# A change to a kernel

A Trainium2 kernel in raw Bass. Each change is traced through the code before it is run; then its result is given, and at the end why.

## The inputs

The reference program's inputs, by name, type and shape:

~~~text
x: float32 [16, 56, 256]
ctx_1024: float32 [16, 1500, 128]
mask_BxS2_bf1: bool [16, 1500]
L0_xattn_Wq: float32 [256, 2048]
L0_xattn_Wk: float32 [128, 1024]
L0_xattn_Wv: float32 [128, 1024]
L0_xattn_Wo: float32 [2048, 256]
L0_ffn_factors: float32 [8, 256, 256]
L0_ffn_bias: float32 [256]
L1_xattn_Wq: float32 [256, 2048]
L1_xattn_Wk: float32 [128, 2048]
L1_xattn_Wv: float32 [128, 2048]
L1_xattn_Wo: float32 [2048, 256]
L1_xattn_gq: float32 [128]
L1_xattn_gk: float32 [128]
L1_ffn_w_router: float32 [256, 16]
L1_ffn_we1: float32 [16, 256, 128]
L1_ffn_we3: float32 [16, 256, 128]
L1_ffn_we2: float32 [16, 128, 256]
L1_ffn_ws1: float32 [256, 512]
L1_ffn_ws3: float32 [256, 512]
L1_ffn_ws2: float32 [512, 256]
~~~

## The kernel

This version passes the check below. Parts that the changes do not touch are left out, as marked.

~~~python
import collections
import itertools
from collections import namedtuple
from contextlib import ExitStack
import concourse.bass as bass
from concourse import mybir
F32 = mybir.dt.float32
F32R = mybir.dt.float32r
BF16 = mybir.dt.bfloat16
U8 = mybir.dt.uint8
ALU = mybir.AluOpType
ACT = mybir.ActivationFunctionType
AX = mybir.AxisListType
B, QS, D = 16, 56, 256
S, C = 1500, 128
H, HD, G0 = 16, 128, 8
KT, NT = 125, 12
QW, HALF = H * QS, H * QS // 2
TT, NTT = 112, 8
KC = D // 128
RANK, E, HS = 8, 16, 512
# ... lines 22 to 30 left out
NPROD, NPROD_ACT, LAG_N, NLOW = 5, 2, 3, 4
# ... lines 32 to 35 left out
def plan():
    made = collections.Counter()
    def add(kind, b):
# ... lines 39 to 60 left out
def need(eng, sem, value):
    if isinstance(value, int) and value <= 0:
        return
    eng.wait_ge(sem, value)
def layer_norm_vector(dve, m, s):
    for j in range(NTT):
        dve.bn_stats(m.stats[:, j, :], m.x[:, j, :]).then_inc(s.ln_stats, 1)
    dve.wait_ge(s.ln_stats, NTT)
    for j in range(NTT):
        dve.bn_aggr(m.meanvar[:, j, :], m.stats[:, j, :]).then_inc(s.ln_aggr, 1)
    dve.wait_ge(s.ln_aggr, NTT)
    dve.tensor_scalar(m.vareps[:, :], m.meanvar[:, :, 1], LN_EPS, None, ALU.add).then_inc(s.ln_var, 1)
    dve.wait_ge(s.ln_std, 1)
    dve.reciprocal(m.rstd[:, :], m.std[:, :]).then_inc(s.ln_rstd, 1)
    dve.wait_ge(s.ln_rstd, 1)
    for j in range(NTT):
        dve.tensor_scalar(m.xn[:, j, :], m.x[:, j, :], m.meanvar[:, j, 0:1], m.rstd[:, j:j + 1],
                          ALU.subtract, ALU.mult).then_inc(s.xn, 1)
def layer_norm_scalar(act, m, s):
    act.wait_ge(s.ln_var, 1)
    act.activation(m.std[:, :], m.vareps[:, :], ACT.Sqrt).then_inc(s.ln_std, 1)
# ... lines 82 to 86 left out
PRE = [("fold", 0, i) for i in range(8)] + [("turn", half, kc) for half in range(2) for kc in range(KC)]
PRE += [("gram", 0, g) for g in range(NG)] + [("valid", 0, 0)] + [("q", 0, h) for h in range(H)]
for h in range(H):
# ... lines 90 to 92 left out
PRE_RING = [job for job in PRE if job[0] not in "MT"]
PRE_SIDE = [job for job in PRE if job[0] in "MT"]
NPRE = 5
def copied_by(job):
    kind, half, i = job
    return {"fold": "dve", "gram": "dve", "valid": "dve", "turn": "dve"}.get(kind) or ("dve" if half == 0 and i % 2 else "act")
def copied(job):
# ... lines 100 to 107 stand in the diff
        side = [ctx.enter_context(nc.psum_tensor(f"{tag}_side{i}", [128, 512], F32)) for i in range(3)]
        wqT = m.spare[:, :].rearrange("p (h d) -> p h d", d=D)
        wkT0 = m.land[:, 0:G0 * C].rearrange("p (g c) -> p g c", c=C)
        nat = m.spare[0:KT, 0:NT * C].rearrange("p (t c) -> p t c", c=C)
        xn_most = m.xq[0:TT, :, :].rearrange("p (j a) c -> p j (a c)", a=2)
        xn_rest = m.top[0:TT, 0:2 * D].rearrange("p (j d) -> p j d", d=D)
        xn = lambda j: xn_most[:, j, :] if j < 6 else xn_rest[:, j - 6, :]
        wkT1 = sb("wkT1", [HD, H, C], F32)
        fold_hi, fold_lo = sb("fold_hi", [128, H, KC, C], F32R), sb("fold_lo", [128, H, KC, C], F32R)
        xhi, xlo = sb("xhi", [128, KC, QW], F32R), sb("xlo", [128, KC, QW], F32R)
        stats, meanvar = sb("stats", [TT, NTT, 6], F32), sb("meanvar", [TT, NTT, 2], F32)
        vareps, std, rstd = sb("vareps", [TT, NTT], F32), sb("std", [TT, NTT], F32), sb("rstd", [TT, NTT], F32)
# ... lines 120 to 123 left out
        ld_wq = (s.ld_wq0, s.ld_wq1, s.ld_wq2, s.ld_wq3)
        bank_of = lambda job: bk[PRE_RING.index(job) % NPRE]
        side_of = lambda job: side[PRE_SIDE.index(job) % 3]
# ... lines 127 to 129 left out
        q_first = m.qs[:, 0, :, :].rearrange("p h q -> p (h q)")
        @block.sync
        def _(sp):
            sp.dma_start(wkT0[:, :, :], a.wkT0).then_inc(s.ld_w0, 16)
            sp.dma_start(wqT[:, 0:4, :], a.wqT0[:, 0:4, :]).then_inc(ld_wq[0], 16)
            sp.dma_start(m.x[:, :, :], a.x).then_inc(s.ld_x, 16)
            for i in range(1, 4):
                sp.dma_start(wqT[:, 4 * i:4 * i + 4, :], a.wqT0[:, 4 * i:4 * i + 4, :]).then_inc(ld_wq[i], 16)
            sp.dma_start(m.ident[:, :], a.ident).then_inc(s.ld_ident, 16)
            sp.dma_start(wkT1[:, :, :], a.wkT1).then_inc(s.ld_w1, 16)
            sp.dma_start(masku[:, :, :], a.mask_cols).then_inc(s.ld_mask, 16)
            sp.dma_start(m.row_of[:, :], a.row_of).then_inc(s.ld_const, 16)
            sp.wait_ge(s.ready, 8)
            sp.dma_start(m.land[:, :], a.ctxT[:, 0, :]).then_inc(s.ld_land, 16)
            sp.dma_start(nat[:, :, :], a.ctxN[0, :, :, :]).then_inc(s.ld_nat, 16)
            sp.wait_ge(s.ctx_lo, NLOW)
# ... lines 146 to 150 left out
        def _(act):
            def root(half):
                four = slice(4 * half, 4 * half + 4)
                act.wait_ge(s.ln_var, half + 1)
                act.activation(std[:, four], vareps[:, four], ACT.Sqrt).then_inc(s.ln_std, 1)
            for job in PRE_RING:
                kind, half, i = job
                bank, n = bank_of(job), PRE_RING.index(job) + 1
# ... lines 159 to 162 left out
                if job == ("q", 0, 6):
                    act.wait_ge(s.ld_land, 16)
                    act.activation(m.chi0[:, :], m.land[:, :], ACT.Copy).then_inc(s.ctx_hi, 1)
                if job == ("q", 1, 0):
                    act.wait_ge(s.on_act, copied(("q", 0, 14)))
                    act.wait_ge(s.on_dve, copied(("q", 0, 15)))
                    act.activation(m.qhi0[:, :], q_first, ACT.Copy).then_inc(s.q_hi, 1)
# ... lines 170 to 176 stand in the diff
                elif kind == "gram":
                    act.wait_ge(s.ready, n)
                    act.activation(m.norm_hi[:, 512 * i:512 * i + 512], bank[:, :], ACT.Copy).then_inc(s.g_hi, 1)
                elif kind == "turn":
                    act.wait_ge(s.ready, n)
                    act.activation(xhi[:, i, half_of(half)], bank[:, 0:HALF], ACT.Copy).then_inc(s.x_hi, 1)
                elif kind == "q" and copied_by(job) == "act":
                    act.wait_ge(s.ready, n)
                    act.activation(q_rows(half, i), bank[:, 0:HALF].rearrange("p (b q) -> p b q", q=QS), ACT.Copy).then_inc(s.on_act, 1)
        @block.gpsimd
        def _(pool):
            for i in range(NLOW):
                pool.wait_ge(s.ctx_hi, 1)
# ... lines 190 to 196 stand in the diff
                tiles = range(4 * half, 4 * half + 4)
                for j in tiles:
                    dve.bn_stats(stats[:, j, :], m.x[:, j, :]).then_inc(s.ln_stats, 1)
                for j in tiles:
                    dve.wait_ge(s.ln_stats, j + 1)
                    dve.bn_aggr(meanvar[:, j, :], stats[:, j, :]).then_inc(s.ln_aggr, 1)
                four = slice(4 * half, 4 * half + 4)
                dve.wait_ge(s.ln_aggr, 4 * half + 4)
                dve.tensor_scalar(vareps[:, four], meanvar[:, four, 1], LN_EPS, None, ALU.add).then_inc(s.ln_var, 1)
            def norm_rows(half):
                four = slice(4 * half, 4 * half + 4)
                dve.wait_ge(s.ln_std, half + 1)
                dve.reciprocal(rstd[:, four], std[:, four]).then_inc(s.ln_rstd, 1)
                dve.wait_ge(s.ln_rstd, half + 1)
                for j in range(4 * half, 4 * half + 4):
                    dve.tensor_scalar(xn(j), m.x[:, j, :], meanvar[:, j, 0:1], rstd[:, j:j + 1],
                                      ALU.subtract, ALU.mult).then_inc(s.xn, 1)
            def side_job(job):
                kind, half, i = job
                bank, n = side_of(job), PRE_SIDE.index(job)
                dve.wait_ge(s.side_pe, n + 1)
                if kind == "M":
                    t, cols = i // 2, half_of(i % 2)
                    bias = m.mask_bias[:, 0, t:t + 1]
                    if t == 0:
                        dve.wait_ge(s.const, 5)
                        dve.tensor_scalar(m.top[:, cols], bank[0:KT, 0:HALF], bias, None, ALU.add).then_inc(s.side_dve, 1)
                    else:
                        dve.wait_ge(s.side_dve, n - 1)
                        dve.scalar_tensor_tensor(m.top[:, cols], bank[0:KT, 0:HALF], bias, m.top[:, cols], ALU.add, ALU.max).then_inc(s.side_dve, 1)
                else:
                    turned = bank[0:TT, 0:4 * KT].rearrange("p (j k) -> p j k", k=KT)
                    dve.tensor_reduce(m.negmax[:, 4 * i:4 * i + 4], turned, AX.X, ALU.max, negate=True).then_inc(s.side_dve, 1)
            def make_shift():
                dve.wait_ge(s.side_dve, len(PRE_SIDE))
                dve.wait_ge(s.ld_ident, 16)
# ... lines 233 to 239 stand in the diff
            dve.memset(m.eps[:, :], RMS_EPS).then_inc(s.const, 1)
            for job in PRE:
                kind, half, i = job
                if kind in "MT":
                    side_job(job)
                    if job == PRE_SIDE[-1]:
                        make_shift()
                    continue
                bank, n = bank_of(job), PRE_RING.index(job) + 1
# ... lines 249 to 257 left out
                if job == ("gram", 0, 1):
                    dve.wait_ge(s.ld_mask, 16)
                    dve.tensor_scalar(m.mask_bias[:, :, :], masku[:, :, :], MASKED, -MASKED, ALU.mult, ALU.add).then_inc(s.const, 1)
                    dve.tensor_copy(maskf[:, :, :], masku[:, :, :]).then_inc(s.mcount, 1)
                    dve.wait_ge(s.mcount, 1)
                    dve.tensor_reduce(msum[:, :], maskf[:, :, :], AX.X, ALU.add).then_inc(s.mcount, 1)
                if copied_by(job) != "dve":
                    continue
                dve.wait_ge(s.ready, n)
                if kind == "fold":
                    dve.wait_ge(s.f_hi, i + 1)
                    dve.scalar_tensor_tensor(pair(fold_lo, i), bank[:, :], SCALE, pair(fold_hi, i).bitcast(F32),
                                             ALU.mult, ALU.subtract).then_inc(s.on_dve, 1)
                elif kind == "gram":
                    dve.wait_ge(s.g_hi, i + 1)
                    cols = slice(512 * i, 512 * i + 512)
                    dve.tensor_tensor(m.norm_lo[:, cols], bank[:, :], m.norm_hi[:, cols].bitcast(F32),
                                      ALU.subtract).then_inc(s.on_dve, 1)
                elif kind == "valid":
                    dve.tensor_scalar(m.valid[:, :], bank[:, 0:B], 1.0, None, ALU.min).then_inc(s.on_dve, 1)
                elif kind == "turn":
                    dve.wait_ge(s.x_hi, 2 * half + i + 1)
                    dve.tensor_tensor(xlo[:, i, half_of(half)], bank[:, 0:HALF], xhi[:, i, half_of(half)].bitcast(F32),
                                      ALU.subtract).then_inc(s.on_dve, 1)
                else:
                    dve.tensor_copy(q_rows(half, i), bank[:, 0:HALF].rearrange("p (b q) -> p b q", q=QS)).then_inc(s.on_dve, 1)
        @block.tensor
        def _(pe):
            def side_job(job):
# ... lines 287 to 289 left out
                if kind == "M":
                    if i == 0:
                        pe.wait_ge(s.ctx_hi, 1)
                        pe.wait_ge(s.q_hi, 1)
# ... lines 294 to 302 left out
            for job in PRE:
# ... lines 304 to 309 left out
                if n >= NPRE:
                    old = PRE_RING[n - NPRE]
                    pe.wait_ge(s.on_act if copied_by(old) == "act" else s.on_dve, copied(old))
                if kind == "fold":
                    pe.wait_ge(s.ld_w0, 16)
                    pe.wait_ge(ld_wq[i // 2], 16)
                    for c in range(4):
                        h, kc = 2 * i + c // 2, c % 2
# ... lines 318 to 350 left out
def first_attention(nc, m, a, tag, sem):
# ... lines 352 to 356 left out
    with ExitStack() as ctx:
        sb = lambda n, sh, dt: ctx.enter_context(nc.sbuf_tensor(f"{tag}_{n}", sh, dt))
# ... lines 359 to 362 left out
        nat = [m.spare[0:KT, 0:NT * C].rearrange("p (t c) -> p t c", c=C), sb("nat1", [KT, NT, C], F32)]
        xq = m.xq
# ... lines 365 to 369 left out
        shift = [m.shift0, sb("shift1", [TT, QW], F32R)]
# ... lines 371 to 418 left out
        def _(act):
# ... lines 420 to 443 left out
            def exp(b, t):
# ... lines 445 to 449 left out
                for i in range(2):
                    act.wait_ge(s.scores, 2 * (NT * b + t) + i + 1)
                    act.activation(P[t % NP][:, HALF * i:HALF * i + HALF], bank_of("S", t, i)[0:KT, 0:HALF], ACT.Exp,
                                   bias=m.mask_bias[:, b, t:t + 1]).then_inc(s.probs, 1)
# ... lines 454 to 477 left out
        def _(pool):
            def context_low(b, i):
                pool.wait_ge(s.ctx_hi, b)
                cols = slice(S // NLOW * i, S // NLOW * (i + 1))
# ... lines 482 to 489 left out
            def add(b, t):
# ... lines 491 to 514 left out
        def _(dve):
            def keep_max(n):
                b, t, half = JOBS[n].b, JOBS[n].i // 2, JOBS[n].i % 2
                cols = slice(HALF * half, HALF * half + HALF)
                bank = side[n % 3][0:KT, 0:HALF]
                bias = m.mask_bias[:, b, t:t + 1]
# ... lines 521 to 576 left out
            def invert(b):
                dve.wait_ge(s.den, b + 1)
                dve.reciprocal(m.inv[0:QBLK, :], bank_of("D", 0, 0)[0:QBLK, 0:TT]).then_inc(s.inv, 1)
# ... lines 580 to 584 left out
                    dve.tensor_tensor(o[:, half, :], bank_of("E", 0, half)[:, 0:HALF], o[:, half, :],
                                      ALU.mult).then_inc(s.o_done, 1)
# ... lines 587 to 606 left out
        def _(pe):
            def scores_half(b, t, half):
# ... lines 609 to 614 left out
                cols = slice(HALF * half, HALF * half + HALF)
# ... lines 616 to 620 left out
            def values_half(b, t, half):
# ... lines 622 to 626 left out
                cols = slice(HALF * half, HALF * half + HALF)
# ... lines 628 to 647 left out
            def side_job(n):
# ... lines 649 to 670 left out
                else:
                    t, g = (i // DVE_G, i % DVE_G) if kind == "N" else (i, DVE_G)
                    keys, cols = slice(KT * t, KT * t + KT), slice(512 * g, 512 * g + 512)
# ... lines 674 to 699 left out
def second_attention(nc, m, a, tag, sem):
# ... lines 701 to 704 left out
    with ExitStack() as ctx:
        sb = lambda n, sh, dt: ctx.enter_context(nc.sbuf_tensor(f"{tag}_{n}", sh, dt))
# ... lines 707 to 710 left out
        nat = [m.nat0, sb("nat1", [KT, NT, C], F32)]
# ... lines 712 to 739 left out
        def _(act):
# ... lines 741 to 746 left out
            def exp(b, par, t):
# ... lines 748 to 782 left out
        def _(pool):
# ... lines 784 to 786 left out
            def add(b, par, t):
# ... lines 788 to 803 left out
        def _(dve):
            def scale_scores(b, par, t):
# ... lines 806 to 808 left out
                rk = m.rk[:, bass.ds(b, 1), t, :].rearrange("p o (a h) -> p (o a) h", a=2).unsqueeze(3)
# ... lines 810 to 815 left out
            def invert(b):
                dve.wait_ge(s.den, b + 1)
                need(dve, s.o_done, 2 * b)
                for half in range(2):
                    dve.reciprocal(inv[:, half, :], norm_banks[:, half, 0:HALF]).then_inc(s.inv, 1)
# ... lines 821 to 851 left out
        def _(pe):
            def scores_half(b, par, t, half):
# ... lines 854 to 859 left out
                cols = slice(HALF * half, HALF * half + HALF)
# ... lines 861 to 866 left out
            def values_half(b, par, t, half):
# ... lines 868 to 875 left out
                cols = slice(HALF * half, HALF * half + HALF)
# ... lines 877 to 906 left out
            def values_fold(i, heads):
                for h in heads:
                    last = pe.matmul(slots[:, 0, i, 0:HALF], m.vo[:, h, 128 * i:128 * i + 128], m.qs[:, 0:8, h, :], start=h == 0, stop=h == H - 1)
# ... lines 910 to 922 left out
            values_fold(0, range(4, H)).then_inc(s.y_pe, 1)
            values_fold(1, range(H)).then_inc(s.y_pe, 1)
MID = [("y", 0, 0), ("y", 0, 1), ("y", 1, 0), ("o", 0, 0), ("o", 0, 1), ("ya", 1, 1)]
MID += [("t1", 0, 0), ("t1", 0, 1), ("f", 0, 0), ("f", 0, 1), ("y", 1, 1), ("t2", 0, 0), ("t2", 0, 1), ("o", 1, 0), ("o", 1, 1)]
for h in range(H + 1):
    MID += [("q", 0, h)] if h < H else []
# ... lines 929 to 947 stand in the diff
        dve.bn_stats(m.stats[:, j, :], m.x[:, j, :]).then_inc(s.ln_stats, 1)
    for j in tiles:
        dve.wait_ge(s.ln_stats, j + 1)
        dve.bn_aggr(m.meanvar[:, j, :], m.stats[:, j, :]).then_inc(s.ln_aggr, 1)
    four = slice(4 * half, 4 * half + 4)
    dve.wait_ge(s.ln_aggr, 4 * half + 4)
    dve.tensor_scalar(m.vareps[:, four], m.meanvar[:, four, 1], LN_EPS, None, ALU.add).then_inc(s.ln_var, 1)
    dve.wait_ge(s.ln_std, half + 1)
    dve.reciprocal(m.rstd[:, four], m.std[:, four]).then_inc(s.ln_rstd, 1)
    dve.wait_ge(s.ln_rstd, half + 1)
    for j in tiles:
        dve.tensor_scalar(m.xn[:, j, :], m.x[:, j, :], m.meanvar[:, j, 0:1], m.rstd[:, j:j + 1],
                          ALU.subtract, ALU.mult).then_inc(s.xn, 1)
def layer_norm_half_scalar(act, m, s, half):
    four = slice(4 * half, 4 * half + 4)
    act.wait_ge(s.ln_var, half + 1)
    act.activation(m.std[:, four], m.vareps[:, four], ACT.Sqrt).then_inc(s.ln_std, 1)
def between_layers(nc, m, a, tag, sem):
# ... lines 966 to 972 stand in the diff
        yT = m.xnT
# ... lines 974 to 987 stand in the diff
        block = ctx.enter_context(nc.Block())
        bank_of = lambda job: bk[RING.index(job) % NRING]
        qs_of = lambda half, h: m.qs[:, 8 * half:8 * half + 8, h, :]
        wide = lambda bank: bank[:, 0:HALF].rearrange("p (b q) -> p b q", q=QS)
        @block.sync
        def _(sp):
# ... lines 994 to 1001 stand in the diff
            sp.wait_ge(s.ready, RING.index(("y", 1, 1)) + 1)
            sp.dma_start(m.vo[:, :, :], a.wo1).then_inc(s.ld_next, 16)
            sp.wait_ge(s.ld_next, 64)
        @block.gpsimd
        def _(pool):
            for i in range(2):
# ... lines 1008 to 1027 stand in the diff
                if job == ("t1", 0, 0) or job == ("q", 0, 3):
# ... lines 1029 to 1078 stand in the diff
                    two = m.x[:, 4 * half + 2 * i:4 * half + 2 * i + 2, :]
                    dve.tensor_tensor(two, bank[0:TT, :].rearrange("p (j d) -> p j d", d=D), two, ALU.add).then_inc(s.on_dve, 1)
                    if i == 1:
                        dve.wait_ge(s.on_dve, taken(job))
                        layer_norm_half_vector(dve, m, s1, half)
                elif kind == "f":
                    dve.wait_ge(s.bias, half + 1)
                    two = m.x[:, 4 * half + 2 * i:4 * half + 2 * i + 2, :]
                    dve.scalar_tensor_tensor(two, bank[0:TT, :].rearrange("p (j d) -> p j d", d=D), float(RANK) ** -0.5, two,
                                             ALU.mult, ALU.add).then_inc(s.on_dve, 1)
                    if i == 1:
# ... lines 1090 to 1120 stand in the diff
                        last = pe.matmul(bank[:, 0:HALF], m.vo[:, h, 128 * i:128 * i + 128], qs_of(half, h), start=h == 0, stop=h == H - 1)
                    if kind == "ya":
                        continue
                elif kind == "o":
                    pe.wait_ge(s.on_act, taken(("y", half, 1)))
                    for c in range(4):
                        j = 4 * half + 2 * i + c // 2
                        last = pe.transpose(bank[0:TT, 128 * c:128 * c + 128], yT[:, c % 2, TT * j:TT * j + TT], m.ident[:, :])
                elif kind in ("t1", "t2"):
                    pe.wait_ge((s1 if kind == "t1" else s2).xn, 4 * half + 4)
                    for c in range(4):
                        j = 4 * half + c
                        last = pe.transpose(bank[:, TT * c:TT * c + TT], m.xn[:, j, 128 * i:128 * i + 128], m.ident[0:TT, 0:TT])
                elif kind == "f":
                    pe.wait_ge(s.on_act, taken(("t1", half, 1)))
                    pe.wait_ge(s.fac, 1)
                    for c in range(2):
                        j = 4 * half + 2 * i + c
                        for kc in range(KC):
# ... lines 1140 to 1154 stand in the diff
                else:
                    pe.wait_ge(s.on_dve, taken(("r", half, i)))
                    pe.wait_ge(s.ld_wk, 16)
                    last = pe.matmul(bank[:, 0:HALF], wkT[:, i, :], qn[i % 2][:, :], start=True, stop=True)
                last.then_inc(s.ready, 1)
SHARED, NW, NWE, NHID, NPART = 4, 6, 3, 3, 5
# ... lines 1161 to 1164 left out
SEQ += [("t", 2), ("t", 3), ("Y", 0), ("route", 0), ("W", 4), ("W", 5), ("W", 6), ("W", 7), ("W", 8), ("Y", 1)]
for u in range(2 * SHARED + 1, NU):
    SEQ += [("W", u), ("Y", u - 7)]
SEQ += [("Y", len(GROUPS) - 1)]
def group_of(u):
    return next(g for g, (units, half) in enumerate(GROUPS) if u in units)
def last_group_of(e):
    return max(group_of(u) for u in range(NU) if UNITS[u][0] == e)
def added_before(g):
# ... lines 1174 to 1180 stand in the diff
        yT = [m.land[:, 0:QW].rearrange("p (k c) -> p k c", k=KC), sb("yT", [128, KC, HALF], F32)]
        wr = sb("wr", [128, KC, E], F32)
        lmax = sb("lmax", [TT, NTT], F32)
        lsub = sb("lsub", [TT, NTT, E], F32)
        ex = sb("ex", [TT, NTT, E + 4], F32)
        best = sb("best", [TT, NTT, 8], F32)
        rest = sb("rest", [TT, NTT, E + 4], F32)
        sel = sb("sel", [TT, NTT, E], F32)
        top = sb("top", [TT, NTT], F32)
        rtop = sb("rtop", [TT, NTT], F32)
        cw = sb("cw", [TT, NTT, E], F32)
        we = [sb(f"we{i}", [128, 2 * KC * 128 + D], F32) for i in range(NWE)]
        silu = [sb(f"silu{i}", [128, HALF], F32) for i in range(2)]
        hid = [sb(f"hid{i}", [128, HALF], F32) for i in range(NHID)]
        xhi, xlo = sb("xhi", [128, KC, QW], F32R), sb("xlo", [128, KC, QW], F32R)
        whi = [sb(f"whi{i}", [128, 2 * KC * 128 + D], F32R) for i in range(NW)]
        wlo = [sb(f"wlo{i}", [128, 2 * KC * 128 + D], F32R) for i in range(NW)]
# ... lines 1198 to 1201 left out
        bank_o = lambda i: bk[(4, 5, 6, 7)[i]]
        bank_y = lambda i: bk[(6, 7)[i]]
        bank_t = lambda i: bk[(4, 5, 6, 7)[i]]
        bank_route = bk[6]
        bank_h1 = lambda u: bk[u % 2]
        bank_h3 = lambda u: bk[2 + u % 2]
        def bank_out(half, j):
            return bk[4 + 2 * half + j // 2][0:TT, D * (j % 2):D * (j % 2) + D]
        @block.sync
        def _(sp):
            sp.dma_start(wr[:, :, :], a.w_router).then_inc(s.ld_r, 16)
            for e in range(NEXP):
                if e >= NWE:
                    sp.wait_ge(s.w_lo, e - NWE + 1)
# ... lines 1216 to 1219 left out
            for half in range(2):
                for i in range(2):
                    sp.wait_ge(s.add, 4 * (len(GROUPS) - 2 + half) + 2 * i + 2)
                    tiles = slice(4 * half + 2 * i, 4 * half + 2 * i + 2)
                    sp.dma_start(out[:, tiles, :], m.x[:, tiles, :]).then_inc(s.st_out, 16)
            sp.wait_ge(s.st_out, 64)
        @block.scalar
        def _(act):
            def weights_high(e):
                act.wait_ge(s.ld_e, 16 * (e + 1))
                if e >= NW:
                    act.wait_ge(s.y, 2 * last_group_of(e - NW) + 2)
                act.activation(whi[e % NW][:, :], we[e % NWE][:, :], ACT.Copy).then_inc(s.w_hi, 1)
            def tokens_high(half):
                for kc in range(KC):
                    n = 2 * half + kc
                    act.wait_ge(s.t_pe, n + 1)
                    act.activation(m.xnT[:, kc, half_of(half)], bank_t(n)[:, 0:HALF], ACT.Copy).then_inc(s.t_act, 1)
# ... lines 1238 to 1279 left out
        def _(pool):
            def weights_low(e):
                if e >= NW:
                    pool.wait_ge(s.y, 2 * last_group_of(e - NW) + 2)
                pool.wait_ge(s.w_hi, e + 1)
                pool.tensor_tensor(wlo[e % NW][:, :], we[e % NWE][:, :], whi[e % NW][:, :].bitcast(F32), ALU.subtract).then_inc(s.w_lo, 1)
# ... lines 1286 to 1298 left out
        def _(dve):
            def rows_in(half):
                for i in range(2 * half, 2 * half + 2):
                    dve.wait_ge(s.o_pe, i + 1)
                    two = m.x[:, 2 * i:2 * i + 2, :]
                    dve.tensor_tensor(two, bank_o(i)[0:TT, :].rearrange("p (j d) -> p j d", d=D), two, ALU.add).then_inc(s.o_dve, 1)
                dve.wait_ge(s.o_dve, 2 * half + 2)
            def hidden(u):
                dve.wait_ge(s.silu, u + 1)
                dve.wait_ge(s.h3, u + 1)
                need(dve, s.h_lo, u - NHID + 1)
                dve.tensor_tensor(hid[u % NHID][:, :], bank_h3(u)[:, 0:HALF], silu[u % 2][:, :], ALU.mult).then_inc(s.hid, 1)
            def hidden_low(u):
                if u >= NPART:
                    dve.wait_ge(s.y, 2 * group_of(u - NPART) + 2)
                dve.wait_ge(s.h_hi, u + 1)
                dve.tensor_tensor(hlo[u % NPART][:, :], hid[u % NHID][:, :], hhi[u % NPART][:, :].bitcast(F32),
                                  ALU.subtract).then_inc(s.h_lo, 1)
            def add_rows(g, i):
# ... lines 1318 to 1321 left out
                for j in range(2 * i, 2 * i + 2):
                    weight = 1.0 / (TOPK + 1.0) if e < SHARED else cw[:, 4 * half + j, e - SHARED:e - SHARED + 1]
                    row = m.x[:, 4 * half + j, :]
                    dve.scalar_tensor_tensor(row, bank_out(half, j), weight, row, ALU.mult, ALU.add).then_inc(s.add, 1)
            def norm_sums(half):
# ... lines 1327 to 1334 left out
                dve.tensor_scalar(m.vareps[:, four], m.meanvar[:, four, 1], LN_EPS, None, ALU.add).then_inc(s.ln_var, 1)
            def norm_rows(half):
                four = slice(4 * half, 4 * half + 4)
                dve.wait_ge(s.ln_std, half + 1)
                dve.reciprocal(m.rstd[:, four], m.std[:, four]).then_inc(s.ln_rstd, 1)
                dve.wait_ge(s.ln_rstd, half + 1)
                for j in range(4 * half, 4 * half + 4):
                    dve.tensor_scalar(m.xn[:, j, :], m.x[:, j, :], m.meanvar[:, j, 0:1], m.rstd[:, j:j + 1],
                                      ALU.subtract, ALU.mult).then_inc(s.xn, 1)
            def logits():
                lg = bank_route[0:TT, 0:NTT * E].rearrange("p (j e) -> p j e", e=E)
                dve.wait_ge(s.route, 1)
                dve.tensor_reduce(lmax[:, :], lg, AX.X, ALU.max).then_inc(s.logit, 1)
                dve.wait_ge(s.logit, 1)
                dve.tensor_tensor(lsub[:, :, :], lg, lmax[:, :].unsqueeze(2).to_broadcast([TT, NTT, E]),
                                  ALU.subtract).then_inc(s.logit, 1)
            def keep_best():
                dve.wait_ge(s.exp, 1)
                for j in range(NTT):
                    dve.max(best[:, j, :], ex[:, j, :]).then_inc(s.best, 1)
                dve.wait_ge(s.best, NTT)
                dve.memset(best[:, :, TOPK:8], -1.0).then_inc(s.best, 1)
# ... lines 1357 to 1373 stand in the diff
            norm_rows(0)
            rows_in(1)
            hidden(0)
            norm_sums(1)
            hidden_low(0)
# ... lines 1379 to 1387 left out
            for u in range(SHARED, NU):
# ... lines 1389 to 1392 left out
                if u > 2 * SHARED:
                    add_rows(u - 7, 1)
                if u == 5:
                    keep_best()
                if u == 6:
# ... lines 1398 to 1404 stand in the diff
            for i in range(2):
                add_rows(len(GROUPS) - 1, i)
        @block.tensor
        def _(pe):
            def gates(u):
                e, half = UNITS[u]
                pe.wait_ge(s.w_lo, e + 1)
                pe.wait_ge(s.x_lo, half + 1)
                hi, lo = whi[e % NW], wlo[e % NW]
                for which, bank, made, free in ((0, bank_h1(u), s.h1, s.silu), (1, bank_h3(u), s.h3, s.hid)):
                    need(pe, free, u - 1)
                    for kc in range(KC):
                        rows = slice(256 * which + 128 * kc, 256 * which + 128 * kc + 128)
                        pe.matmul(bank[:, 0:HALF], lo[:, rows], xhi[:, kc, half_of(half)], start=kc == 0, stop=False)
                        pe.matmul(bank[:, 0:HALF], hi[:, rows], xlo[:, kc, half_of(half)], start=False, stop=False)
                        last = pe.matmul(bank[:, 0:HALF], hi[:, rows], xhi[:, kc, half_of(half)], start=False, stop=kc == KC - 1)
                    last.then_inc(made, 1)
            def rows_out(g):
                units, half = GROUPS[g]
                pe.wait_ge(s.t_act, 2 * half + 2)
                if g == 1:
                    pe.wait_ge(s.logit, 2)
                need(pe, s.add, added_before(g))
                for j in range(4):
                    tokens = slice(TT * j, TT * j + TT)
                    y = bank_out(half, j)
                    for u in units:
                        e = UNITS[u][0]
                        if j == 0:
                            pe.wait_ge(s.h_lo, u + 1)
# ... lines 1435 to 1440 left out
            for kind, i in SEQ:
# ... lines 1442 to 1458 left out
                elif kind == "t":
                    half, kc = i // 2, i % 2
# ... lines 1461 to 1477 left out
def build(nc, a, out):
    with ExitStack() as ctx:
        sb = lambda n, sh, dt: ctx.enter_context(nc.sbuf_tensor(n, sh, dt))
# ... lines 1481 to 1483 left out
        m.rk = sb("rk", [KT, B, NT, H], F32)
        m.ident = sb("ident", [128, 128], F32)
        m.ones = sb("ones", [128, 128], F32)
        m.row_of = sb("row_of", [128, 255], F32)
# ... lines 1488 to 1490 left out
        def with_norm_buffers(run, *args):
            with ExitStack() as inner:
                add = lambda n, sh: inner.enter_context(nc.sbuf_tensor(f"{args[0]}_{n}", sh, F32))
# ... lines 1494 to 1497 left out
        kept = ExitStack()
        m.spare = kept.enter_context(nc.sbuf_tensor("spare", [128, H * D], F32))
# ... lines 1500 to 1516 left out
        with ExitStack() as early:
            m.wvT1 = early.enter_context(nc.sbuf_tensor("wvT1", [HD, H, C], F32))
            m.nat0 = early.enter_context(nc.sbuf_tensor("nat0", [KT, NT, C], F32))
# ... lines 1520 to 1563 left out
~~~

## The check

Each version is built for the chip and then run in the instruction-level simulator with its race detector on. The run must end, and the outputs must be finite and agree with the reference within bounds. A version can fail by a data race, a semaphore race, a deadlock, NaN or inf, wrong values, a read of memory that it has not written, or a refusal by the build. The simulator fills memory that was never written with NaN and refuses most reads of bytes that still belong to an earlier tile. The race detector takes semaphore waits and drains, with what follows from them, as order. Queue order serves between TensorE's matmuls and transposes, except in the row-tile case below; on another engine it does not order a compute instruction's write after an earlier compute instruction's read, whatever the distance. It also counts as data races, when nothing orders them, two engines on one PSUM bank and 32-partition quadrant, reads included; two matmuls from different row tiles of one tiling mode into one bank and quadrant; and two Pool instructions in which different Q7 cores both read or both write the same 16 partitions, the cores being counted from each operand's start partition. A wait on an engine's compute instruction covers its earlier compute instructions. Most reads of SBUF or PSUM bytes last written under another tensor's name are refused, padding included.

## Change 1, to the kernel above

~~~diff
--- before.py
+++ after.py
@@ -100,8 +100,8 @@
     return sum(copied_by(j) == copied_by(job) for j in PRE_RING[:PRE_RING.index(job) + 1])
 def before_attention(nc, m, a, tag, sem):
     s = semaphores(sem, tag, LN_SEMAPHORES + ["ld_x", "ld_mask", "ld_const", "ld_ident", "ld_w0", "ld_wq0", "ld_wq1", "ld_wq2", "ld_wq3", "ld_w1", "ld_land", "ld_nat", "const", "ready",
-                 "on_act", "on_dve", "f_hi", "g_hi", "x_hi", "mcount", "ctx_hi", "q_hi", "ctx_lo", "q_lo", "nat_hi",
-                 "side_pe", "side_dve", "shift"])
+                 "on_act", "on_dve", "f_hi", "g_hi", "x_hi", "mcount", "ctx_hi", "q_hi", "ctx_lo", "kept",
+                 "side_pe", "side_dve"])
     with ExitStack() as ctx:
         sb = lambda n, sh, dt: ctx.enter_context(nc.sbuf_tensor(f"{tag}_{n}", sh, dt))
         bk = [ctx.enter_context(nc.psum_tensor(f"{tag}_bk{i}", [128, 512], F32)) for i in range(NPRE)]
@@ -170,7 +170,7 @@
                 if job == ("q", 1, 5):
                     act.wait_ge(s.ld_nat, 16)
                     act.wait_ge(s.ready, PRE_RING.index(("turn", 1, 1)) + 1)
-                    act.activation(m.xq[:, :, :].bitcast(F32R), nat[:, :, :], ACT.Copy).then_inc(s.nat_hi, 1)
+                    act.activation(m.xq[:, :, :].bitcast(F32R), nat[:, :, :], ACT.Copy).then_inc(s.kept, 1)
                 if kind == "fold":
                     act.wait_ge(s.ready, n)
                     act.activation(pair(fold_hi, i), bank[:, :], ACT.Copy, scale=SCALE).then_inc(s.f_hi, 1)
@@ -190,7 +190,7 @@
                 cols = slice(S // NLOW * i, S // NLOW * (i + 1))
                 pool.tensor_tensor(m.clo0[:, cols], m.land[:, cols], m.chi0[:, cols].bitcast(F32), ALU.subtract).then_inc(s.ctx_lo, 1)
             pool.wait_ge(s.q_hi, 1)
-            pool.tensor_tensor(m.qlo0[:, :], q_first, m.qhi0[:, :].bitcast(F32), ALU.subtract).then_inc(s.q_lo, 1)
+            pool.tensor_tensor(m.qlo0[:, :], q_first, m.qhi0[:, :].bitcast(F32), ALU.subtract).then_inc(s.kept, 1)
         @block.vector
         def _(dve):
             def norm_sums(half):
@@ -233,7 +233,7 @@
                 dve.tensor_tensor(m.shift0[:, :].rearrange("p (j c) -> p j c", c=TT),
                                   m.negmax[:, :].unsqueeze(2).to_broadcast([TT, QBLK, TT]),
                                   m.ident[0:TT, 0:TT].unsqueeze(1).to_broadcast([TT, QBLK, TT]),
-                                  ALU.mult).then_inc(s.shift, 1)
+                                  ALU.mult).then_inc(s.kept, 1)
             dve.memset(m.ones[:, :], 1.0).then_inc(s.const, 1)
             dve.memset(m.ones_r[:, :].bitcast(F32), 1.0).then_inc(s.const, 1)
             dve.memset(m.inv[:, :], 0.0).then_inc(s.const, 1)
@@ -929,19 +929,24 @@
     MID += [("ms", 0, h - 1)] if h >= 1 else []
     MID += [("t1", 1, 0), ("t1", 1, 1), ("f", 1, 0), ("f", 1, 1)] if h == 5 else []
     MID += [("t2", 1, 0), ("t2", 1, 1)] if h == 10 else []
-for h in range(H + 6):
+for h in range(H + 10):
     MID += [("q", 1, h)] if h < H else []
     MID += [("ms", 1, h - 1)] if 1 <= h <= H else []
-    MID += [("r", 0, h - 5)] if 5 <= h < H + 5 else []
-    MID += [("k", 0, h - 6)] if h >= 6 else []
+    MID += [("r", 0, h - 9)] if 9 <= h < H + 9 else []
+    MID += [("k", 0, h - 10)] if h >= 10 else []
 for h in range(H + 1):
     MID += [("r", 1, h)] if h < H else []
     MID += [("k", 1, h - 1)] if h >= 1 else []
 RING = [job for job in MID if job[0] not in ("ms", "ya")]
 NRING = 7
-TAKEN_BY = {"y": "act", "t1": "act", "t2": "act", "q": "act", "k": "act", "o": "dve", "f": "dve", "r": "dve"}
+NWQ = 4
+def taken_by(job):
+    kind, half, i = job
+    if kind == "q":
+        return "dve" if half == 0 and i % 2 else "act"
+    return {"y": "act", "t1": "act", "k": "act", "o": "dve", "f": "dve", "r": "dve", "t2": "dve"}.get(kind)
 def taken(job):
-    return sum(TAKEN_BY[j[0]] == TAKEN_BY[job[0]] for j in RING[:RING.index(job) + 1])
+    return sum(taken_by(j) == taken_by(job) for j in RING[:RING.index(job) + 1])
 def layer_norm_half_vector(dve, m, s, half):
     tiles = range(4 * half, 4 * half + 4)
     for j in tiles:
@@ -966,7 +971,7 @@
     s1 = semaphores(sem, tag + "1", LN_SEMAPHORES)
     s2 = semaphores(sem, tag + "2", LN_SEMAPHORES)
     s = semaphores(sem, tag, ["ld_fac", "ld_bias", "ld_wq", "ld_wk", "ld_g", "ld_next", "ready", "on_act", "on_dve", "fac", "gain",
-                 "zero", "ident_r", "bias", "rk_std", "rk_inv", "sq", "ms", "std", "rinv", "r_hi", "r_lo", "qn"])
+                 "zero", "one_r", "bias", "rk_std", "rk_inv", "x_hi", "w_hi", "w_lo", "sq", "sq_hi", "sq_lo", "ms", "std", "rinv", "r_hi", "r_lo"])
     with ExitStack() as ctx:
         sb = lambda n, sh, dt: ctx.enter_context(nc.sbuf_tensor(f"{tag}_{n}", sh, dt))
         bk = [ctx.enter_context(nc.psum_tensor(f"{tag}_bk{i}", [128, 512], F32)) for i in range(8)]
@@ -974,14 +979,19 @@
         fac = sb("fac", [128, KC, RANK, D], F32)
         fsum = sb("fsum", [128, KC, D], F32)
         bias = sb("bias", [TT, D], F32)
-        wq = sb("wq", [128, KC, H * HD], F32)
+        wq = fac[:, :, :, :].rearrange("p k r d -> p k (r d)")
+        wqh = [sb(f"wqh{i}", [128, KC, HD], F32R) for i in range(NWQ)]
+        wql = [sb(f"wql{i}", [128, KC, HD], F32R) for i in range(NWQ)]
+        xhi, xlo = sb("xhi", [128, KC, QW], F32R), sb("xlo", [128, KC, QW], F32R)
         wkT = sb("wkT", [HD, H, C], F32)
         gains = sb("gains", [HD, 2], F32)
         gain = sb("gain", [HD, 1], F32)
         ident_r = sb("ident_r", [128, 128], F32R)
+        one_r = sb("one_r", [128, 128 + H - 1], F32R)
         sq = [sb(f"sq{i}", [HD, HALF], F32) for i in range(2)]
+        sqh = [sb(f"sqh{i}", [HD, HALF], F32R) for i in range(2)]
+        sql = [sb(f"sql{i}", [HD, HALF], F32R) for i in range(2)]
         std = [sb(f"std{i}", [H, HALF], F32) for i in range(2)]
-        rinv = [sb(f"rinv{i}", [H, HALF], F32) for i in range(2)]
         rhi = [sb(f"rhi{i}", [128, HALF], F32R) for i in range(2)]
         rlo = [sb(f"rlo{i}", [128, HALF], F32R) for i in range(2)]
         qn = [sb(f"qn{i}", [HD, HALF], F32) for i in range(2)]
@@ -994,8 +1004,9 @@
             sp.dma_start(fac[:, :, :, :], a.factors).then_inc(s.ld_fac, 16)
             sp.dma_start(bias[:, :], a.bias.to_broadcast([TT, D])).then_inc(s.ld_bias, 16)
             sp.dma_start(gains[:, :], a.gains).then_inc(s.ld_g, 16)
+            sp.dma_start(wkT[:, :, :], a.wkT1).then_inc(s.ld_wk, 16)
+            sp.wait_ge(s.fac, 1)
             sp.dma_start(wq[:, :, :], a.wq1).then_inc(s.ld_wq, 16)
-            sp.dma_start(wkT[:, :, :], a.wkT1).then_inc(s.ld_wk, 16)
             sp.dma_start(m.land[:, :], a.ctxT[:, 0, :]).then_inc(s.ld_next, 16)
             sp.dma_start(m.nat0[:, :, :], a.ctxN[0, :, :, :]).then_inc(s.ld_next, 16)
             sp.dma_start(m.wvT1[:, :, :], a.wvT1).then_inc(s.ld_next, 16)
@@ -1008,20 +1019,44 @@
                 pool.memset(rhi[i][:, :].bitcast(F32), 0.0).then_inc(s.zero, 1)
                 pool.memset(rlo[i][:, :].bitcast(F32), 0.0).then_inc(s.zero, 1)
             pool.wait_ge(s.ld_bias, 16)
-            for half in range(2):
+            def weights_low(n):
+                need(pool, s.ready, RING.index(("q", (n - NWQ) // H, (n - NWQ) % H)) + 1 if n >= NWQ else 0)
+                pool.wait_ge(s.w_hi, n + 1)
+                pool.tensor_tensor(wql[n % NWQ][:, :, :], wq[:, :, HD * (n % H):HD * (n % H) + HD], wqh[n % NWQ][:, :, :].bitcast(F32),
+                                   ALU.subtract).then_inc(s.w_lo, 1)
+            def square_low(n):
+                need(pool, s.ms, n - 1)
+                pool.wait_ge(s.sq_hi, n + 1)
+                pool.tensor_tensor(sql[n % 2][:, :], sq[n % 2][:, :], sqh[n % 2][:, :].bitcast(F32), ALU.subtract).then_inc(s.sq_lo, 1)
+            def add_bias(half):
                 pool.wait_ge(s1.xn, 4 * half + 4)
                 four = m.x[:, 4 * half:4 * half + 4, :]
                 pool.tensor_tensor(four, four, bias[:, :].unsqueeze(1).to_broadcast([TT, 4, D]), ALU.add).then_inc(s.bias, 1)
+            add_bias(0)
+            for n in range(NWQ - 1):
+                weights_low(n)
+            for n in range(2 * H):
+                if n == 3:
+                    add_bias(1)
+                square_low(n)
+                if n + NWQ - 1 < 2 * H:
+                    weights_low(n + NWQ - 1)
         @block.scalar
         def _(act):
             def root(half):
                 act.wait_ge(s.ms, H * half + H)
                 act.activation(std[half][:, :], bk[7][0:H, 0:HALF], ACT.Sqrt, bias=m.eps[0:H, 0:1], scale=1.0 / HD).then_inc(s.std, 1)
             def round_inverse(half):
-                act.wait_ge(s.rinv, half + 1)
+                act.wait_ge(s.rinv, 4 * half + 4)
                 act.wait_ge(s.zero, 4)
-                act.activation(rhi[half][0:H, :], rinv[half][:, :], ACT.Copy).then_inc(s.r_hi, 1)
-            act.activation(ident_r[:, :], m.ident[:, :], ACT.Copy).then_inc(s.ident_r, 1)
+                act.activation(rhi[half][0:H, :], std[half][:, :], ACT.Copy).then_inc(s.r_hi, 1)
+            def weights_high(n):
+                act.wait_ge(s.ld_wq, 16)
+                need(act, s.ready, RING.index(("q", (n - NWQ) // H, (n - NWQ) % H)) + 1 if n >= NWQ else 0)
+                act.activation(wqh[n % NWQ][:, :, :], wq[:, :, HD * (n % H):HD * (n % H) + HD], ACT.Copy).then_inc(s.w_hi, 1)
+            act.activation(m.rk[:, :, :, :], m.rk[:, :, :, :], ACT.Sqrt).then_inc(s.rk_std, 1)
+            act.activation(ident_r[:, :], m.ident[:, :], ACT.Copy).then_inc(s.one_r, 1)
+            act.activation(one_r[:, :], m.row_of[:, 128 - H:255], ACT.Copy).then_inc(s.one_r, 1)
             for job in MID:
                 kind, half, i = job
                 cols = slice(HALF * half, HALF * half + HALF)
@@ -1029,50 +1064,68 @@
                     layer_norm_half_scalar(act, m, s1, half if kind == "t1" else 1)
                 if job == ("y", 1, 1) or job == ("q", 0, 8):
                     layer_norm_half_scalar(act, m, s2, 0 if kind == "y" else 1)
-                if job == ("q", 0, 13):
-                    act.activation(m.rk[:, :, :, :], m.rk[:, :, :, :], ACT.Sqrt).then_inc(s.rk_std, 1)
+                if job == ("y", 1, 0):
+                    for n in range(NWQ - 1):
+                        weights_high(n)
                 if job == ("q", 1, 2):
                     round_inverse(0)
-                if job == ("k", 0, 11):
+                if job == ("k", 0, 13):
                     round_inverse(1)
                 if kind == "ms" and i == H - 1:
                     root(half)
-                if TAKEN_BY.get(kind) != "act":
+                if taken_by(job) != "act" and kind not in ("t2", "q"):
                     continue
                 bank = bank_of(job)
                 act.wait_ge(s.ready, RING.index(job) + 1)
                 if kind == "y":
                     act.activation(yT[:, i, cols], bank[:, 0:HALF], ACT.Copy).then_inc(s.on_act, 1)
-                elif kind in ("t1", "t2"):
+                elif kind == "t1":
                     act.activation(m.xnT[:, i, cols], bank[:, 0:HALF], ACT.Copy).then_inc(s.on_act, 1)
+                elif kind == "t2":
+                    act.activation(xhi[:, i, cols], bank[:, 0:HALF], ACT.Copy).then_inc(s.x_hi, 1)
                 elif kind == "q":
-                    need(act, s.ms, H * half + i - 1)
+                    n = H * half + i
+                    need(act, s.sq_lo, n - 1)
                     act.activation(sq[i % 2][:, :], bank[:, 0:HALF], ACT.Square).then_inc(s.sq, 1)
-                    act.activation(qs_of(half, i), wide(bank), ACT.Copy).then_inc(s.on_act, 1)
+                    if taken_by(job) == "act":
+                        act.activation(qs_of(half, i), wide(bank), ACT.Copy).then_inc(s.on_act, 1)
+                    act.wait_ge(s.sq, n + 1)
+                    need(act, s.ms, n - 1)
+                    act.activation(sqh[i % 2][:, :], sq[i % 2][:, :], ACT.Copy).then_inc(s.sq_hi, 1)
+                    if n + NWQ - 1 < 2 * H:
+                        weights_high(n + NWQ - 1)
                 else:
                     act.activation(qs_of(half, i), wide(bank), ACT.Copy).then_inc(s.on_act, 1)
         @block.vector
         def _(dve):
-            def invert(half):
+            def invert(half, part):
                 dve.wait_ge(s.std, half + 1)
-                dve.reciprocal(rinv[half][:, :], std[half][:, :]).then_inc(s.rinv, 1)
+                piece = std[half][:, TT * part:TT * part + TT]
+                dve.reciprocal(piece, piece).then_inc(s.rinv, 1)
+            def inverse_low(half):
                 dve.wait_ge(s.r_hi, half + 1)
                 dve.wait_ge(s.zero, 4)
-                dve.tensor_tensor(rlo[half][0:H, :], rinv[half][:, :], rhi[half][0:H, :].bitcast(F32), ALU.subtract).then_inc(s.r_lo, 1)
+                dve.tensor_tensor(rlo[half][0:H, :], std[half][:, :], rhi[half][0:H, :].bitcast(F32), ALU.subtract).then_inc(s.r_lo, 1)
             dve.wait_ge(s.ld_fac, 16)
             dve.tensor_reduce(fsum[:, :, :], fac[:, :, :, :].rearrange("p k r d -> p k d r"), AX.X, ALU.add).then_inc(s.fac, 1)
             dve.wait_ge(s.ld_g, 16)
             dve.tensor_scalar(gain[:, :], gains[:, 0:1], gains[:, 1:2], SCALE, ALU.mult, ALU.mult).then_inc(s.gain, 1)
+            dve.wait_ge(s.rk_std, 1)
+            for i in range(B):
+                dve.reciprocal(m.rk[:, i, :, :], m.rk[:, i, :, :]).then_inc(s.rk_inv, 1)
             for job in RING:
                 kind, half, i = job
-                if TAKEN_BY[kind] != "dve":
+                if taken_by(job) != "dve":
                     continue
                 if job == ("r", 0, 0):
-                    invert(0)
+                    for part in range(4):
+                        invert(0, part)
+                    inverse_low(0)
                     dve.wait_ge(s.gain, 1)
-                    dve.wait_ge(s.rk_std, 1)
-                if job == ("r", 0, 12):
-                    invert(1)
+                if kind == "r" and half == 0 and 10 <= i < 14:
+                    invert(1, i - 10)
+                if job == ("r", 0, 15):
+                    inverse_low(1)
                 bank = bank_of(job)
                 dve.wait_ge(s.ready, RING.index(job) + 1)
                 if kind == "o":
@@ -1090,31 +1143,41 @@
                         dve.wait_ge(s.on_dve, taken(job))
                         dve.wait_ge(s1.xn, 4 * half + 4)
                         layer_norm_half_vector(dve, m, s2, half)
+                elif kind == "t2":
+                    dve.wait_ge(s.x_hi, 2 * half + i + 1)
+                    dve.tensor_tensor(xlo[:, i, HALF * half:HALF * half + HALF], bank[:, 0:HALF],
+                                      xhi[:, i, HALF * half:HALF * half + HALF].bitcast(F32), ALU.subtract).then_inc(s.on_dve, 1)
+                elif kind == "q":
+                    dve.wait_ge(s.sq, H * half + i + 1)
+                    dve.tensor_copy(qs_of(half, i), wide(bank)).then_inc(s.on_dve, 1)
                 else:
                     need(dve, s.ready, RING.index(("k", half, i - 2)) + 1 if i >= 2 else 0)
                     if half == 1 and i < 2:
                         dve.wait_ge(s.ready, RING.index(("k", 0, H - 2 + i)) + 1)
-                    dve.wait_ge(s.on_act, taken(("q", half, i)))
+                    dve.wait_ge(s.on_act if taken_by(("q", half, i)) == "act" else s.on_dve, taken(("q", half, i)))
                     dve.scalar_tensor_tensor(qn[i % 2][:, :].rearrange("p (b q) -> p b q", q=QS), wide(bank), gain[:, 0:1],
                                              qs_of(half, i), ALU.mult, ALU.mult).then_inc(s.on_dve, 1)
-                    if half == 0:
-                        dve.reciprocal(m.rk[:, i, :, :], m.rk[:, i, :, :]).then_inc(s.rk_inv, 1)
         @block.tensor
         def _(pe):
             for job in MID:
                 kind, half, i = job
                 cols = slice(HALF * half, HALF * half + HALF)
                 if kind == "ms":
-                    pe.wait_ge(s.sq, H * half + i + 1)
+                    pe.wait_ge(s.sq_lo, H * half + i + 1)
+                    pe.wait_ge(s.one_r, 2)
                     if half == 1 and i == 0:
                         pe.wait_ge(s.std, 1)
-                    pe.matmul(bk[7][:, 0:HALF], m.row_of[:, 127 - i:255 - i], sq[i % 2][:, :], start=i == 0, stop=i == H - 1).then_inc(s.ms, 1)
+                    one = one_r[:, H - 1 - i:H - 1 - i + 128]
+                    pe.matmul(bk[7][:, 0:HALF], one, sql[i % 2][:, :], start=i == 0, stop=False)
+                    pe.matmul(bk[7][:, 0:HALF], one, sqh[i % 2][:, :], start=False, stop=i == H - 1).then_inc(s.ms, 1)
                     continue
                 n = RING.index(("y", half, i) if kind == "ya" else job)
                 bank = bk[n % NRING]
                 if n >= NRING and job != ("y", 1, 1):
                     old = RING[n - NRING]
-                    pe.wait_ge(s.on_act if TAKEN_BY[old[0]] == "act" else s.on_dve, taken(old))
+                    pe.wait_ge(s.on_act if taken_by(old) == "act" else s.on_dve, taken(old))
+                    if old[0] == "q":
+                        pe.wait_ge(s.sq, H * old[1] + old[2] + 1)
                 if kind in ("y", "ya"):
                     heads = {"ya": range(0, H // 2), "y": range(H // 2 if (half, i) == (1, 1) else 0, H)}[kind]
                     for h in heads:
@@ -1140,15 +1203,16 @@
                             last = pe.matmul(bank[0:TT, D * c:D * c + D], m.xnT[:, kc, TT * j:TT * j + TT], fsum[:, kc, :],
                                              start=kc == 0, stop=kc == KC - 1)
                 elif kind == "q":
-                    pe.wait_ge(s.on_act, taken(("t2", half, 1)))
-                    if half == 0 and i == 0:
-                        pe.wait_ge(s.ld_wq, 16)
+                    pe.wait_ge(s.on_dve, taken(("t2", half, 1)))
+                    n = H * half + i
+                    pe.wait_ge(s.w_lo, n + 1)
                     for kc in range(KC):
-                        last = pe.matmul(bank[:, 0:HALF], wq[:, kc, HD * i:HD * i + HD], m.xnT[:, kc, cols],
-                                         start=kc == 0, stop=kc == KC - 1)
+                        pe.matmul(bank[:, 0:HALF], wql[n % NWQ][:, kc, :], xhi[:, kc, cols], start=kc == 0, stop=False)
+                        pe.matmul(bank[:, 0:HALF], wqh[n % NWQ][:, kc, :], xlo[:, kc, cols], start=False, stop=False)
+                        last = pe.matmul(bank[:, 0:HALF], wqh[n % NWQ][:, kc, :], xhi[:, kc, cols], start=False, stop=kc == KC - 1)
                 elif kind == "r":
                     pe.wait_ge(s.r_lo, half + 1)
-                    pe.wait_ge(s.ident_r, 1)
+                    pe.wait_ge(s.one_r, 2)
                     one = ident_r[:, i:i + 1].to_broadcast([128, 128])
                     pe.matmul(bank[:, 0:HALF], one, rlo[half][:, :], start=True, stop=False)
                     last = pe.matmul(bank[:, 0:HALF], one, rhi[half][:, :], start=False, stop=True)
@@ -1174,7 +1238,7 @@
     return max([0] + [4 * f + 4 for f in range(g) if GROUPS[f][1] == GROUPS[g][1]])
 def after_attention(nc, m, a, out, tag, sem):
     s = semaphores(sem, tag, LN_SEMAPHORES + ["ld_r", "ld_e", "pad", "o_pe", "o_dve", "y_pe", "y_act", "t_pe", "t_act", "x_hi", "x_lo",
-                 "route", "logit", "exp", "best", "rest", "rt", "cw", "w_hi", "w_lo", "h1", "h3", "silu", "hid", "h_hi", "h_lo", "y", "add", "st_out"])
+                 "route", "logit", "exp", "best", "rt", "w_hi", "w_lo", "h1", "h3", "silu", "hid", "h_hi", "h_lo", "y", "add", "st_out"])
     with ExitStack() as ctx:
         sb = lambda n, sh, dt: ctx.enter_context(nc.sbuf_tensor(f"{tag}_{n}", sh, dt))
         bk = [ctx.enter_context(nc.psum_tensor(f"{tag}_bk{i}", [128, 512], F32)) for i in range(8)]
@@ -1357,17 +1421,17 @@
             def drop_best():
                 dve.wait_ge(s.best, NTT + 1)
                 for j in range(NTT):
-                    dve.match_replace(rest[:, j, :], best[:, j, :], ex[:, j, :], 0.0).then_inc(s.rest, 1)
+                    dve.match_replace(rest[:, j, :], best[:, j, :], ex[:, j, :], 0.0).then_inc(s.rt, 1)
             def weights():
-                dve.wait_ge(s.rest, NTT)
+                dve.wait_ge(s.rt, NTT)
                 dve.tensor_tensor(sel[:, :, :], ex[:, :, 0:E], rest[:, :, 0:E], ALU.subtract).then_inc(s.rt, 1)
-                dve.wait_ge(s.rt, 1)
+                dve.wait_ge(s.rt, NTT + 1)
                 dve.tensor_reduce(top[:, :], sel[:, :, :], AX.X, ALU.add).then_inc(s.rt, 1)
-                dve.wait_ge(s.rt, 2)
+                dve.wait_ge(s.rt, NTT + 2)
                 dve.reciprocal(rtop[:, :], top[:, :]).then_inc(s.rt, 1)
-                dve.wait_ge(s.rt, 3)
+                dve.wait_ge(s.rt, NTT + 3)
                 dve.scalar_tensor_tensor(cw[:, :, :], sel[:, :, :], TOPK / (TOPK + 1.0),
-                                         rtop[:, :].unsqueeze(2).to_broadcast([TT, NTT, E]), ALU.mult, ALU.mult).then_inc(s.cw, 1)
+                                         rtop[:, :].unsqueeze(2).to_broadcast([TT, NTT, E]), ALU.mult, ALU.mult).then_inc(s.rt, 1)
             dve.memset(ex[:, :, E:E + 4], -1.0).then_inc(s.pad, 1)
             rows_in(0)
             norm_sums(0)
@@ -1398,7 +1462,7 @@
                     drop_best()
                 if u == 7:
                     weights()
-                    dve.wait_ge(s.cw, 1)
+                    dve.wait_ge(s.rt, NTT + 4)
                 if u == 8:
                     add_rows(1, 0)
                     add_rows(1, 1)
~~~

### Trace

1. Hunks in order.
- before_attention: semaphores `q_lo`, `nat_hi`, `shift` become one, `kept`; three `then_inc` lines follow.
- MID: `r`/`k` of half 0 lag by 9 and 10; `NWQ = 4`; `taken_by` gives odd `q` of half 0 and `t2` to the Vector engine.
- between_layers semaphores: adds `x_hi, w_hi, w_lo, sq_hi, sq_lo`, renames `ident_r` to `one_r`, drops `qn`.
- Buffers: `wq` becomes a view of `fac`; new `wqh, wql, xhi, xlo, one_r, sqh, sql`; `rinv` buffers go.
- DMA: `wkT` first, then `wait_ge(s.fac, 1)`, then `wq`.
- Pool: `weights_low`, `square_low`, `add_bias`.
- Scalar: `weights_high`, split squares, `rk` root moved first.
- Vector: `invert` in four pieces, in place; `rk` reciprocals early; `t2` and `q` branches.
- Tensor: split `ms` and `q`.
- after_attention: `rest` and `cw` fold into `rt`.

2. Can different increments meet a wait on `kept`? Scalar, Pool and Vector each add 1, but no printed line waits on it, so no value can be met ambiguously. Lines left out are not altered and are taken not to name the removed semaphores. It closes on the printed lines.

3. `rt`: every increment and wait is on Vector. Eight from `match_replace`, then 9, 10, 11, 12; the waits are `NTT`, `NTT+1`, `+2`, `+3`, and `NTT + 4` before `cw` is read. Counts agree.
Semaphore budget: 3 become 1 (−2), between_layers goes from 23 to 27 (+4), after_attention −2: net zero.

4. Does the `wq` load overwrite `fac` while it is read? `fac` holds 2·8·256 = 4096 words, the view is [128, 2, 2048], same bytes. The sole reader, `tensor_reduce(fsum...)`, increments `s.fac`, and SP waits for 1. The name written and read is one tensor. Act waits `ld_wq`; Pool gets there through `w_hi`. Closed.

5. Weight slots, n % 4. Act n=4 waits for ready of ("q",0,0). PE read slot 0 by then, and that job waited `w_lo` 1, so Pool's read of `wqh[0]` is done too. n=16 waits for ("q",0,12), n=31 for ("q",1,11). `weights_low` has the same wait plus `w_hi`. PE's `w_lo, n+1` covers both parts.

6. Squares, two slots. `Square` n=2 waits `sq_lo` 1: Pool has read `sq[0]`, itself after `sq_hi` 1, so Scalar's own read has finished. `sqh[0]` rewritten waits `ms` 1, whose matmul came after `sq_lo` 1. `sql` waits the same. n=31 needs `sq_lo` 30 and `ms` 30. The RAW on `sq` is closed by `act.wait_ge(s.sq, n + 1)`.
`one_r` copies `row_of` 112:255, 143 columns; slice 15−i:143−i is `row_of` 127−i:255−i, the old operand.

7. Bank conflicts. `t2`: Act copies to `xhi`, Vector waits `x_hi, 2 * half + i + 1` before reading the bank, and PE reuses it after `on_dve`. Odd `q`: Act squares, Vector waits `s.sq, H*half+i+1` before copying; reuse waits for both `taken(old)` and `s.sq`. Even `q` has two Act reads, the later counted in `on_act`. `ms` uses bank 7, outside the ring of 7, and half 1 waits `s.std, 1`. No pair is unordered.

8. Are counts in `taken` right? `on_act` increments for y, t1, act-owned q and k; `on_dve` for o, f, t2, dve-owned q and r, once per job in ring order. `ya` and `ms` give None. The q-to-xhi/xlo order is `on_dve, taken(("t2", half, 1))`, and Vector waited on `x_hi`, so it covers both.

9. Could the engines block in a cycle near the start of q? Ring indices: f 7–8, ("y",1,1) 9, t2 10–11, o 12–13, q0 14, q5 19, t1(1) 20–21, f(1) 22–23, q6 24. Vector at ("o",1,1) needs the root Act does before q3. Act reaches there needing q0 to q2, whose banks come from f00, f01, y11, and `w_lo` 3, given before Pool's loop. Pool blocks at n==3 in `add_bias(1)` on `s1.xn` 8, having already made `w_lo` 6 and `sq_lo` 3; Act's root before q3 needs only earlier work. Released.
Vector at ("f",1,1) then waits for the root before q8. Act's q6 and q7 need banks of q3 (Vector copy already done) and q4 (Act), and Pool has passed n=3. No cycle.

10. The late inversion: `invert(1, part)` runs before r(0,10) to r(0,13), needing `std` 2 from `ms(1,15)` at h=16, while r(0,10) is at h=19. `round_inverse(1)` at k(0,13) waits `rinv` 8, given before r(0,13). Vector's `inverse_low(1)` precedes r(0,15) and waits `r_hi` 2; Act needs only k up to (0,12), fed by r(0,12). PE's r(1,0) waits `r_lo` 2. Half 0: `rinv` 4 before r(0,0), `round_inverse(0)` at ("q",1,2), r(0,0) at h=9. Pieces are 4·112 = 448 columns; `inverse_low` reads `std` after `r_hi`, hence after all four. It clears.

11. `rk`: root first on Act, reciprocals after `rk_std`; 16 slices, as before. `rk` is filled in earlier blocks, and the previous text also read it without an in-block wait. Its writer stands in lines left out.
`qs` written by Vector is read by r after `on_dve, taken(q)`; k overwrites it only after PE waited for r's `on_dve`. The y matmuls that read old `qs` precede q on PE, whose matmuls the Trainium skill's tensor-engine page says complete in program order.

12. Operands: F32R stationary and moving pairs match in `ms` and `q`; Pool touches SBUF only, from partition 0. Each q group starts on the low part of kc 0 and stops on the last. The products lo·hi + hi·lo + hi·hi keep precision close to fp32.
Space: added 8192 + 14336 + 572 + 7168 = 30268 bytes, removed 16384 + 3584 = 19968; growth 10300 bytes per partition. The total cannot be formed, since allocations in build are left out.

13. Forecast: no fault is found on the printed lines. The riskiest new access is Vector's second read of the q bank beside Act's `Square`, closed by `dve.wait_ge(s.sq, H * half + i + 1)` with PE's extra wait on `s.sq`. The remaining doubt is the unseen SBUF total. A pass is expected.

Verdict before the run: it passes the check (chance of passing: 77 in 100).

### Result

The version passed the check. It also gave the right result on a Trainium2 chip.

## Why change 1 passed

A near version failed with a data race:

~~~text
PsumBankConflict: PSUM bank conflict (core 0): DVE READ(mid_bk3) and the earlier Activation READ(mid_bk3) both use PSUM bank 3, partitions 0-31, and nothing orders them: the earlier instruction is Activation instruction #1311 and engine DVE is only synchronized with Activation instructions through #1310.
Prior Instruction I-16300 : ACT Activation wait:S[mid_sq_lo]>=2 out=[dt.float32@mid_sq1_set:[[448, 128], [1, 448]]] in=[dt.float32@mid_bk3_set:[[512, 128], [1, 448]], 0, 1, 0] func=ActivationFunctionType.Square  update:S[mid_sq]++1
[cut]
~~~

From that version to this one:

~~~diff
--- before.py
+++ after.py
@@ -1149,4 +1149,5 @@
                                       xhi[:, i, HALF * half:HALF * half + HALF].bitcast(F32), ALU.subtract).then_inc(s.on_dve, 1)
                 elif kind == "q":
+                    dve.wait_ge(s.sq, H * half + i + 1)
                     dve.tensor_copy(qs_of(half, i), wide(bank)).then_inc(s.on_dve, 1)
                 else:
~~~

The riskiest place is the odd `q` bank of half 0, which two engines read. Scalar squares it with `ACT.Square`, and Vector copies the same 448 columns with `dve.tensor_copy(qs_of(half, i), wide(bank))`. `ready` releases both, so by itself it does not order one against the other. In this version `dve.wait_ge(s.sq, H * half + i + 1)` stands between: the Square increments `sq`, so Vector's read starts after Scalar's has ended. PE refills the bank only after `taken(old)` and `pe.wait_ge(s.sq, H * old[1] + old[2] + 1)`.

The near version differs in that one wait and failed there. Its message names a DVE READ and an Activation READ on `mid_bk3`. The Square waits for `mid_sq_lo` at 2 and writes `mid_sq1`, so n - 1 = 2 and the job is ("q", 0, 3): ring index 17, and 17 % 7 = 3. The DVE reader is likely that job's `tensor_copy`; the message does not print it.

The deciding rule, in the check and in the message, counts two engines' reads on one bank and quadrant as a conflict. The Trainium skill's PSUM page says the same of the chip, reads against reads included. The near version on a chip: not run.

The trace in hindsight. The forecast was right. Step 7 decided it: it quoted the `x_hi` wait and the `s.sq` wait as what separates Scalar and Vector on a bank, and step 13 named the second as the riskiest line. The near version's message confirms that choice.

Recounted: semaphores 23 to 27 and net zero; 143 columns of `one_r`; ring indices 14 to 24; `w_lo` 6 at Pool's n == 3; growth 30268 − 19968 = 10300 bytes. All agree. 

Steps 2, 11 and 12 rested partly on left-out lines: other uses of the removed names, the writer of `rk`, and the SBUF total. The pass settles these for the build and the simulator, and the chip run gave the right result.

To carry over. When a change hands a PSUM bank's copy to a second engine while the first still reads that bank, check for a wait on the first engine's read, since the producer's semaphore releases both at once. Check too that the bank's refill waits for both readers.
